# A change to a kernel

A Trainium2 kernel in raw Bass for eight cores. Each change is traced through the code before it is run; then its result is given, and at the end why.

## The inputs

From the reference program:

~~~python
kernel_name = 'mk_prb_d1_jaxref_2048_4272fd'
def setup_inputs(seed: int = 0):
    np.random.seed(seed)
    _w = jnp.asarray
    def _L0_attn_setup():
        import jax, jax.numpy as jnp
        import numpy as np
        HIDDEN = 2048
        HEADS = 16
        HEAD_DIM = HIDDEN // HEADS
        key = jax.random.key(seed)
        ks = jax.random.split(key, 9)
        B, S = (2, 2048)
        x = jax.random.normal(ks[0], (B, S, HIDDEN), dtype=jnp.float32)
        scale = 1.0 / np.sqrt(HIDDEN)
        Wq = jax.random.normal(ks[1], (HIDDEN, HIDDEN), dtype=jnp.float32) * scale
        Wk = jax.random.normal(ks[2], (HIDDEN, HIDDEN), dtype=jnp.float32) * scale
        Wv = jax.random.normal(ks[3], (HIDDEN, HIDDEN), dtype=jnp.float32) * scale
        Wo = jax.random.normal(ks[4], (HIDDEN, HIDDEN), dtype=jnp.float32) * scale
        bq = jnp.zeros((HIDDEN,), dtype=jnp.float32)
        bk = jnp.zeros((HIDDEN,), dtype=jnp.float32)
        bv = jnp.zeros((HIDDEN,), dtype=jnp.float32)
        bo = jnp.zeros((HIDDEN,), dtype=jnp.float32)
        return {'x': x, 'Wq': Wq, 'bq': bq, 'Wk': Wk, 'bk': bk, 'Wv': Wv, 'bv': bv, 'Wo': Wo, 'bo': bo}
    _L0_attn_in = _L0_attn_setup()
    def _L0_ffn_setup():
        import jax, jax.numpy as jnp
        import numpy as np
        TOP_K = 2
        EPS = 1e-06
        key = jax.random.key(seed)
        ks = jax.random.split(key, 5)
        B, S, D, E = (4, 2048, 2048, 8)
        sd = 1.0 / np.sqrt(D)
        return {'x': jax.random.normal(ks[0], (B, S, D), jnp.float32), 'router_w': jax.random.normal(ks[1], (D, E), jnp.float32) * sd, 'router_b': jnp.zeros((E,), jnp.float32), 'expert_w': jax.random.normal(ks[2], (E, D, D), jnp.float32) * sd, 'expert_b': jnp.zeros((E, D), jnp.float32), 'proj_w': jax.random.normal(ks[3], (D, D), jnp.float32) * sd, 'proj_b': jnp.zeros((D,), jnp.float32), 'norm_w': jnp.ones((D,), jnp.float32)}
    _L0_ffn_in = _L0_ffn_setup()
    _d = {
        "L0_attn_x": _L0_attn_in["x"],
        "L0_attn_Wq": _L0_attn_in["Wq"],
        "L0_attn_bq": _L0_attn_in["bq"],
        "L0_attn_Wk": _L0_attn_in["Wk"],
        "L0_attn_bk": _L0_attn_in["bk"],
        "L0_attn_Wv": _L0_attn_in["Wv"],
        "L0_attn_bv": _L0_attn_in["bv"],
        "L0_attn_Wo": _L0_attn_in["Wo"],
        "L0_attn_bo": _L0_attn_in["bo"],
        "L0_ffn_router_w": _L0_ffn_in["router_w"],
        "L0_ffn_router_b": _L0_ffn_in["router_b"],
        "L0_ffn_expert_w": _L0_ffn_in["expert_w"],
        "L0_ffn_expert_b": _L0_ffn_in["expert_b"],
        "L0_ffn_proj_w": _L0_ffn_in["proj_w"],
        "L0_ffn_proj_b": _L0_ffn_in["proj_b"],
        "L0_ffn_norm_w": _L0_ffn_in["norm_w"],
    }
    _x0 = _d["L0_attn_x"]
    _d["L0_attn_x"] = jax.random.normal(jax.random.fold_in(jax.random.key(seed), 1), (8, 2048, 2048), dtype=_x0.dtype)
    del _x0
    return _d
~~~

## The kernel

This version passes the check below. Parts that the changes do not touch are left out, as marked.

~~~python
import numpy as np
import ml_dtypes
from contextlib import ExitStack
import concourse.bass as bass
import concourse.mybir as mybir
from concourse.bass_utils import run_bass_kernel_spmd
F32 = mybir.dt.float32
BF16 = mybir.dt.bfloat16
I32 = mybir.dt.int32
AF = mybir.ActivationFunctionType
ALU = mybir.AluOpType
AX = mybir.AxisListType
PE = mybir.EngineType.PE
NEG = -1e30
S, D, NH, E, HD = 2048, 2048, 16, 8, 128
NT = S // 128
ND = D // 128
NC4 = D // 512
QSCALE = 1.0 / float(np.sqrt(HD))
EPS_LN, EPS_RMS = 1e-5, 1e-6
NS = (2 * S + E * 127) // 128
NV = NC4 * NT
NG = NV + 2 * NH * NC4
def qk_group(n):
    m = n - NV
    chunk, r = divmod(m, 16)
    return NC4 + chunk, r // 4, r % 4, chunk % 2
def by_vector(n):
    return n >= NV and n % 2 == 0
def evicted(n):
    return sum(1 for m in range(n + 1) if by_vector(m) == by_vector(n))
EVICTED = [evicted(n) for n in range(NG)]
XG_AFTER = {NV + 1 + 3 * s: s for s in range(NS)}
NSTEP = NH * NT
PHASES = NC4
PSTEPS = NSTEP // PHASES
MOE_MM = ND + 1
def step_weight(i):
    return 0.5 + 0.325 * (i + 1)
# ... lines 40 to 59 left out
MOE = moe_schedule()
NM = PHASES * NS
FIN = [[m for m, j in MOE[g] if j == MOE_MM - 1] for g in range(NSTEP + 3)]
BEG_STEP = {m: g for g in range(NSTEP) for m, j in MOE[g] if j == 0}
FIN_STEP = {m: g for g in range(NSTEP) for m in FIN[g]}
for _m in range(2, NM):
    assert BEG_STEP[_m] > FIN_STEP[_m - 2]
def banks(g):
    i = g % NT
    if i >= 8:
        return list(range((i + 4) // 4))
    b = 2 * (i % 2)
    return list(range(b, b + (i + 4) // 4))
BANK_FREE = []
_last = {}
for _g in range(NSTEP):
    BANK_FREE.append(max([_last.get(b, 0) for b in banks(_g)]))
    for b in banks(_g):
        _last[b] = _g + 1
def tgroups(g):
    return 1 if g % NT < 8 else 2
TBASE = [sum(tgroups(x) for x in range(g)) for g in range(NSTEP + 1)]
def second_groups(g):
    return sum(1 for x in range(g) if tgroups(x) == 2)
def build_program():
    nc = bass.Bass("TRN2", target_bir_lowering=False)
    def ext(name, shape, dt=F32):
        return nc.dram_tensor(name, shape, dt, kind="ExternalInput").ap()
    def internal(name, shape, dt):
        return nc.dram_tensor(name, shape, dt, kind="Internal").ap()
    dx = ext("x", [S, D])
# ... lines 91 to 96 left out
    dbo, dpb, dnw = ext("bo", [1, D]), ext("pb", [1, D]), ext("nw", [1, D])
# ... lines 98 to 103 left out
    dout = nc.dram_tensor("out", [S, D], F32, kind="ExternalOutput").ap()
    dxn = internal("xn_rows", [S, D], BF16)
# ... lines 106 to 112 left out
    dcat = internal("cat", [NH, 128, S], BF16)
    dz = internal("z", [S, D], F32)
    es = ExitStack()
    def sb(name, shape, dt, where=es, **kw):
        return where.enter_context(nc.sbuf_tensor(name, shape, dt, **kw))
    def ps(name, shape, dt, where):
        return where.enter_context(nc.psum_tensor(name, shape, dt))
# ... lines 120 to 126 left out
    epsr = sb("epsr", [128, 1], F32)
# ... lines 128 to 136 left out
    rrec = sb("rrec", [128, 2], F32)
    ssq = sb("ssq", [128, 2], F32)
    lnv = sb("lnv", [128, 2], F32)
    rstd = sb("rstd", [128, 2], F32)
    es_x = ExitStack()
    xnT = sb("xnT", [128, ND * S], BF16, es_x, side="right")
    xt = [sb(f"xt{i}", [128, D], F32, es_x, side="right") for i in range(2)]
    xn = [sb(f"xn{i}", [128, D], BF16, es_x, side="right") for i in range(2)]
# ... lines 145 to 152 left out
    def rt(name, n, dt=F32):
        return sb("r_" + name, [128, n], dt, es_x, side="right")
# ... lines 155 to 168 left out
    psG = [ps(f"psG{i}", [128, 512], F32, es_p) for i in range(5)]
    es_p.close()
    es_s.close()
    es_x.close()
    es_w = ExitStack()
    W = [sb(f"W{j}", [128, E * 512], BF16, es_w, side="right") for j in range(ND)]
    es_a = ExitStack()
    qt = [sb(f"qt{i}", [128, S], BF16, es_a) for i in range(2)]
    kt = [sb(f"kt{i}", [128, S], BF16, es_a) for i in range(2)]
    vt = [sb(f"vt{i}", [128, S], BF16, es_a) for i in range(2)]
    xgt = [sb(f"xgt{i}", [128, D], BF16, es_a) for i in range(3)]
    pr = [sb(f"pr{i}", [128, S], BF16, es_a) for i in range(2)]
    pt = [sb(f"pt{i}", [128, ND * 256], BF16, es_a) for i in range(2)]
    th = [sb(f"th{i}", [128, 512], F32, es_a) for i in range(2)]
    ys = [sb(f"ys{i}", [128, 512], BF16, es_a) for i in range(3)]
    ot = [sb(f"ot{i}", [128, 256], BF16, es_a) for i in range(2)]
    ebs = [sb(f"ebs{i}", [128, 512], BF16, es_a) for i in range(2)]
    es_q = ExitStack()
    psS = ps("psS", [128, 2048], F32, es_q)
    psP = ps("psP", [128, 1024], BF16, es_q)
    psO = ps("psO", [128, 512], F32, es_q)
    psM = [ps(f"psM{i}", [128, 512], F32, es_q) for i in range(2)]
    es_q.close()
    es_a.close()
    es_e = ExitStack()
    y1 = [sb(f"y1{i}", [128, D], BF16, es_e) for i in range(2)]
    y2 = [sb(f"y2{i}", [128, D], BF16, es_e) for i in range(2)]
    tmp = sb("tmp", [128, D], F32, es_e)
    comb = sb("comb", [128, D], BF16, es_e)
    cT = [sb(f"cT{i}", [128, D], BF16, es_e) for i in range(2)]
    yb = [sb(f"yb{i}", [128, D], F32, es_e) for i in range(2)]
    junk = sb("junk", [128, D], BF16, es_e)
    nwb = sb("nwb", [128, D], BF16, es_e)
    pbb = sb("pbb", [128, D], BF16, es_e)
    es_e.close()
    es_f = ExitStack()
    cat = [sb(f"cat{i}", [128, NH * 256], BF16, es_f) for i in range(2)]
    xf = [sb(f"xf{i}", [128, D], F32, es_f) for i in range(2)]
    zf = [sb(f"zf{i}", [128, D], F32, es_f) for i in range(2)]
    bob = sb("bob", [128, D], BF16, es_f)
    es_f.close()
    es_r = ExitStack()
    psC = [ps(f"psC{i}", [128, 1024], BF16, es_r) for i in range(2)]
    psE = [ps(f"psE{i}", [128, 512], F32, es_r) for i in range(6)]
    es_r.close()
    def sem(name):
        return es.enter_context(nc.semaphore(name))
# ... lines 216 to 220 left out
    d_po = [sem(f"d_po{c}") for c in range(2)]
    d_W = [sem(f"d_W{j}") for j in range(ND)]
    d_q = [sem(f"d_q{i}") for i in range(2)]
    d_k = [sem(f"d_k{i}") for i in range(2)]
    d_v = [sem(f"d_v{i}") for i in range(2)]
    d_xgt = [sem(f"d_xgt{i}") for i in range(3)]
    d_eb = [sem(f"d_eb{i}") for i in range(2)]
    d_y1 = [sem(f"d_y1{i}") for i in range(2)]
    d_y2 = [sem(f"d_y2{i}") for i in range(2)]
    d_yb = [sem(f"d_yb{i}") for i in range(2)]
    d_nw, d_pb, d_bo = sem("d_nw"), sem("d_pb"), sem("d_bo")
    d_cat = [sem(f"d_cat{i}") for i in range(2)]
    d_xf = [sem(f"d_xf{i}") for i in range(2)]
    d_zf = [sem(f"d_zf{i}") for i in range(2)]
    s_xn = [sem(f"s_xn{i}") for i in range(2)]
    s_tok = sem("s_tok")
    s_g = [sem(f"s_g{i}") for i in range(4)]
    s_xg = [sem(f"s_xg{i}") for i in range(2)]
    s_y = [sem(f"s_y{i}") for i in range(3)]
    s_ot = [sem(f"s_ot{i}") for i in range(2)]
    s_z = [sem(f"s_z{i}") for i in range(2)]
    s_out = [sem(f"s_out{i}") for i in range(2)]
    p_xT, p_rt, p_g = sem("p_xT"), sem("p_rt"), sem("p_g")
    p_rank, p_xg = sem("p_rank"), sem("p_xg")
    p_s, p_t, p_pv, p_moe, p_w = sem("p_s"), sem("p_t"), sem("p_pv"), sem("p_moe"), sem("p_w")
    p_c, p_prj, p_o = sem("p_c"), sem("p_prj"), sem("p_o")
    v_ms, v_bn, v_bmu, v_xT, v_dd = sem("v_ms"), sem("v_bn"), sem("v_bmu"), sem("v_xT"), sem("v_dd")
    v_sel, v_slot, v_eo, v_g, v_xg = sem("v_sel"), sem("v_slot"), sem("v_eo"), sem("v_g"), sem("v_xg")
    v_max, v_sc, v_pt, v_y = sem("v_max"), sem("v_sc"), sem("v_pt"), sem("v_y")
    v_comb, v_c, v_prj, v_z, v_out = sem("v_comb"), sem("v_c"), sem("v_prj"), sem("v_z"), sem("v_out")
    a_rs, a_xn, a_xT, a_ex, a_g, a_xg = (sem("a_rs"), sem("a_xn"), sem("a_xT"), sem("a_ex"), sem("a_g"),
                                         sem("a_xg"))
    a_exp, a_th, a_pt, a_o = sem("a_exp"), sem("a_th"), sem("a_pt"), sem("a_o")
    a_tmp, a_c, a_ssq, a_rstd = sem("a_tmp"), sem("a_c"), sem("a_ssq"), sem("a_rstd")
    g_eb, g_y0, g_zx = sem("g_eb"), sem("g_y0"), sem("g_zx")
    def g_sem(n):
        return v_g if by_vector(n) else a_g
    def xnT8(jg, t):
        return xnT.ap().rearrange("p (j t) -> p j t", j=ND)[:, jg * 8:(jg + 1) * 8, t * 128:(t + 1) * 128]
    def three(ap, n):
        return ap.rearrange("p (a b) -> p a b", b=n)
    def pw_rows(j, c):
        return W[j // 2][:, (j % 2) * D + c * 512:(j % 2) * D + (c + 1) * 512]
    def wo_rows(j, c):
        return W[8 + j // 2][:, (j % 2) * D + c * 512:(j % 2) * D + (c + 1) * 512]
    def sync_program(q):
        q.dma_start(out=xt[0][:], in_=dx[0:128, :]).then_inc(d_x[0], 16)
        q.dma_start(out=cb[:], in_=dcb).then_inc(d_c, 16)
        q.dma_start(out=xt[1][:], in_=dx[128:256, :]).then_inc(d_x[1], 16)
        q.dma_start(out=cf[:], in_=dcf).then_inc(d_c, 16)
        q.dma_start(out=cols[:], in_=dcols).then_inc(d_c, 16)
        q.dma_start(out=tokc[:], in_=dtokc).then_inc(d_c, 16)
        q.dma_start(out=s_rb[:], in_=drb.partition_broadcast(128)).then_inc(d_c, 16)
        q.wait_ge(v_ms, 3)
        q.dma_start(out=dtok.rearrange("(p s) o -> p (s o)", p=128), in_=zero[:, 0:NS]).then_inc(d_tz, 16)
        def group_store(n):
            q.wait_ge(g_sem(n), EVICTED[n])
            if n < NV:
                c, t = divmod(n, NT)
                to = dv[t * 128:(t + 1) * 128, c * 512:(c + 1) * 512]
            else:
                chunk, hl, nk, key = qk_group(n)
                h = (chunk - NC4) // 2 * 4 + hl
                to = dqk[key * NH + h, :, nk * 512:(nk + 1) * 512]
            q.dma_start(out=to, in_=gst[n % 4][:]).then_inc(s_g[n % 4], 16)
        for t in range(NT):
            q.wait_ge(a_xn, t + 1)
            if t + 2 < NT:
                q.dma_start(out=xt[t % 2][:], in_=dx[(t + 2) * 128:(t + 3) * 128, :]).then_inc(d_x[t % 2], 16)
            q.dma_start(out=dxn[t * 128:(t + 1) * 128, :], in_=xn[t % 2][:]).then_inc(s_xn[t % 2], 16)
            if t >= 2:
                group_store(t - 2)
        group_store(NT - 2)
        for n in range(NT - 1, NG):
# ... lines 295 to 304 left out
            if n == NV + 80:
# ... lines 306 to 309 left out
                for j in range(8, ND):
                    q.dma_start(out=W[j][:], in_=dwb[j]).then_inc(d_W[j], 16)
        for r in range(4):
            q.wait_ge(s_g[r], 16 * NG // 4)
        for r in range(2):
            q.wait_ge(s_xg[r], 16 * ((NS + 1 - r) // 2))
        def head_load(h):
            b = h % 2
            q.dma_start(out=qt[b][:], in_=dqk[h]).then_inc(d_q[b], 16)
            q.dma_start(out=kt[b][:], in_=dqk[NH + h]).then_inc(d_k[b], 16)
            q.dma_start(out=three(vt[b].ap(), 128),
                        in_=dv[:, h * 128:(h + 1) * 128].rearrange("(t p) d -> p t d", p=128)
                        ).then_inc(d_v[b], 16)
        def xg_load(m):
            q.dma_start(out=xgt[m % 3][:], in_=dxg[m % NS]).then_inc(d_xgt[m % 3], 16)
        head_load(0)
        for j in range(8):
            q.dma_start(out=W[j][:], in_=dwb[j]).then_inc(d_W[j], 16)
        head_load(1)
        for m in range(3):
            xg_load(m)
        for g in range(NSTEP + 3):
            ph, st = divmod(g, PSTEPS)
            if g >= 1:
                for m in FIN[g - 1]:
                    q.wait_ge(v_y, m + 1)
                    s, c = m % NS, m // NS
                    q.dma_start(out=dy[s * 128:(s + 1) * 128, c * 512:(c + 1) * 512], in_=ys[m % 3][:]
                                ).then_inc(s_y[m % 3], 16)
            if g >= 3 and (g - 3) % 2 == 1:
                k = (g - 3) // 2
                h, a = divmod(k, 8)
                q.wait_ge(a_o, k + 1)
                q.dma_start(out=dcat[h, :, a * 256:(a + 1) * 256], in_=ot[k % 2][:]).then_inc(s_ot[k % 2], 16)
            if st == 0 and 0 < ph < PHASES:
                q.wait_ge(d_pc[ph], 16 * ND)
                for j in range(ND):
                    q.wait_ge(p_w, ph * ND - ND + j + 1)
                    q.dma_start(out=W[j][:], in_=dwb[ph * ND + j]).then_inc(d_W[j], 16)
            for m in FIN[g]:
                if m + 3 < NM:
                    q.wait_ge(p_moe, m + 1)
                    xg_load(m + 3)
            if g % NT == 4 and 1 <= g // NT < NH - 1:
                h = g // NT + 1
                q.wait_ge(p_s, (h - 1) * NT)
                q.wait_ge(p_pv, (h - 1) * 8)
                head_load(h)
            if g == FIN_STEP[NM - 1]:
                q.wait_ge(d_po[0], 16 * 8)
                q.wait_ge(d_po[1], 16 * 8)
                for j in range(ND):
                    q.wait_ge(p_w, PHASES * ND - ND + j + 1)
                    q.dma_start(out=W[j][:], in_=dpo[j]).then_inc(d_W[j], 16)
        for t in range(NT):
            q.wait_ge(v_z, t + 1)
            q.dma_start(out=dz[t * 128:(t + 1) * 128, :], in_=yb[t % 2][:]).then_inc(s_z[t % 2], 16)
            if t == NT - 2:
                q.wait_ge(p_c, 2 * NT)
                q.wait_ge(s_ot[0], 16 * NH * 4)
                q.wait_ge(s_ot[1], 16 * NH * 4)
                for b in range(2):
                    q.dma_start(out=three(cat[b].ap(), 256),
                                in_=dcat[:, :, b * 256:(b + 1) * 256].rearrange("h d t -> d h t")
                                ).then_inc(d_cat[b], 16)
        q.wait_ge(s_z[0], 16 * NT // 2)
        q.wait_ge(s_z[1], 16 * NT // 2)
        for t in range(NT):
            if t >= 2:
                q.wait_ge(s_out[t % 2], 16 * (t // 2))
            q.dma_start(out=xf[t % 2][:], in_=dx[t * 128:(t + 1) * 128, :]).then_inc(d_xf[t % 2], 16)
            q.dma_start(out=zf[t % 2][:], in_=dz[t * 128:(t + 1) * 128, :]).then_inc(d_zf[t % 2], 16)
            if t % 2 == 0 and 1 <= t // 2 < 7:
                b = t // 2 + 1
                q.wait_ge(p_o, 8 * NC4 // 4 * 0 + (t // 2) * 2 * NC4)
                q.dma_start(out=three(cat[b % 2].ap(), 256),
                            in_=dcat[:, :, b * 256:(b + 1) * 256].rearrange("h d t -> d h t")
                            ).then_inc(d_cat[b % 2], 16)
            if t >= 1:
                q.wait_ge(v_out, t * NC4)
                q.dma_start(out=dout[(t - 1) * 128:t * 128, :], in_=zf[(t - 1) % 2][:]
                            ).then_inc(s_out[(t - 1) % 2], 16)
        q.wait_ge(v_out, NT * NC4)
        q.dma_start(out=dout[(NT - 1) * 128:, :], in_=zf[(NT - 1) % 2][:]).then_inc(s_out[(NT - 1) % 2], 16)
        q.wait_ge(s_out[0], 16 * NT // 2)
        q.wait_ge(s_out[1], 16 * NT // 2)
    def pool_program(q):
        pieces = iter([(dwb[k], dew[k], d_pc[k // ND]) for k in range(NC4 * ND)]
                      + [(dpo[k], dpw[k], d_po[0]) for k in range(8)]
                      + [(dpo[8 + k], dwo[k], d_po[1]) for k in range(8)])
        def precast(n):
            for _ in range(n):
                to, of, done = next(pieces, (None, None, None))
                if to is not None:
                    q.dma_start(out=to, in_=of).then_inc(done, 16)
        def weights(n):
            if n >= 3:
                q.wait_ge(p_g, 16 * (n - 2))
            of = dwv[n] if n < NC4 else dwqk[n - NC4]
            q.dma_start(out=wr[n % 3][:], in_=of).then_inc(d_wr[n % 3], 16)
        def gather(s):
            if s >= 2:
                q.wait_ge(p_xg, 2 * (s - 1))
            q.indirect_dma_start(out=xgr[s % 2][:], out_offset=None, in_=dxn[:, :],
                                 in_offset=bass.IndirectOffsetOnAxis(ap=idx[:, s:s + 1], axis=0)
                                 ).then_inc(d_xgr[s % 2], 16)
# ... lines 416 to 421 left out
        q.wait_ge(a_xn, NT)
        precast(3)
        q.wait_ge(d_c, 16 * 5)
        q.wait_ge(d_tz, 16)
        q.wait_ge(v_slot, 1)
        for t in range(NT):
            for sl in (sl1, sl2):
                q.indirect_dma_start(out=dtok, out_offset=bass.IndirectOffsetOnAxis(ap=sl[:, t:t + 1], axis=0),
                                     in_=tokc[:, t:t + 1], in_offset=None).then_inc(s_tok, 16)
        precast(5)
        weights(3)
        precast(5)
        weights(4)
        precast(3)
        weights(5)
        q.wait_ge(s_xn[0], 16 * NT // 2)
        q.wait_ge(s_xn[1], 16 * NT // 2)
        q.wait_ge(d_idx, 16)
        for k in range(8):
            for s in range(5 * k, min(5 * k + 5, NS)):
                gather(s)
                precast(1)
            if 6 + k < 12:
                weights(6 + k)
        precast(80)
        for r in range(4):
            q.wait_ge(s_g[r], 16 * NG // 4)
        for r in range(2):
            q.wait_ge(s_xg[r], 16 * ((NS + 1 - r) // 2))
        for b in range(2):
            q.memset(ebs[b][:], 0.0)
        q.drain()
        for c in range(NC4):
            if c >= 2:
                q.wait_ge(p_moe, (c - 1) * NS)
            q.dma_start(out=ebs[c % 2][0:E, :], in_=deb[:, c * 512:(c + 1) * 512]).then_inc(d_eb[c % 2], 16)
        for r in range(3):
            q.wait_ge(s_y[r], 16 * ((NM + 2 - r) // 3))
        q.wait_ge(s_ot[0], 16 * NH * 4)
        q.wait_ge(s_ot[1], 16 * NH * 4)
        def rows(t):
            for y, d_y, sl in ((y1, d_y1, sl1), (y2, d_y2, sl2)):
                q.indirect_dma_start(out=y[t % 2][:], out_offset=None, in_=dy[:, :],
                                     in_offset=bass.IndirectOffsetOnAxis(ap=sl[:, t:t + 1], axis=0)
                                     ).then_inc(d_y[t % 2], 16)
        def residual(t):
            q.dma_start(out=yb[t % 2][:], in_=dxn[t * 128:(t + 1) * 128, :]).then_inc(d_yb[t % 2], 16)
        rows(0)
        residual(0)
        rows(1)
        q.dma_start(out=pbb[:], in_=dpb.partition_broadcast(128)).then_inc(d_pb, 16)
        q.dma_start(out=nwb[:], in_=dnw.partition_broadcast(128)).then_inc(d_nw, 16)
        residual(1)
        q.wait_ge(d_pb, 16)
        for t in range(NT):
            q.wait_ge(d_yb[t % 2], 16 * (t // 2 + 1))
            q.tensor_tensor(yb[t % 2][:], yb[t % 2][:], pbb[:], ALU.add).then_inc(g_y0, 1)
            if t + 2 < NT:
                q.wait_ge(v_comb, t + 1)
                rows(t + 2)
            if 1 <= t < NT - 1:
                q.wait_ge(s_z[(t - 1) % 2], 16 * ((t - 1) // 2 + 1))
                residual(t + 1)
        q.wait_ge(s_z[0], 16 * NT // 2)
        q.wait_ge(s_z[1], 16 * NT // 2)
        q.wait_ge(a_rstd, NT)
        q.dma_start(out=bob[:], in_=dbo.partition_broadcast(128)).then_inc(d_bo, 16)
        q.wait_ge(d_bo, 16)
        for t in range(NT):
            q.wait_ge(d_xf[t % 2], 16 * (t // 2 + 1))
            q.wait_ge(d_zf[t % 2], 16 * (t // 2 + 1))
            q.tensor_tensor(zf[t % 2][:], zf[t % 2][:], bob[:], ALU.add)
            q.drain()
            q.tensor_tensor(zf[t % 2][:], zf[t % 2][:], xf[t % 2][:], ALU.add).then_inc(g_zx, 1)
    def pe_program(q):
        q.wait_ge(d_c, 16 * 5)
        def transpose8(to, of, jg):
            for u in range(8):
                j = jg * 8 + u
                mm = q.transpose(to[:, u * 128:(u + 1) * 128], of[:, j * 128:(j + 1) * 128], ident)
            return mm
        def xn_transposes(t):
            q.wait_ge(a_xn, t + 1)
            for jg in range(2):
                if t:
                    q.wait_ge(v_xT if jg == 0 else a_xT, t)
                transpose8(psT[jg], xn[t % 2], jg).then_inc(p_xT, 1)
        def begin_group(n):
            if n >= 5:
                q.wait_ge(g_sem(n - 5), EVICTED[n - 5])
        def v_group(n):
            c, t = divmod(n, NT)
            begin_group(n)
            for j in range(ND):
                mm = q.matmul(psG[n % 5][:, :], xnT[:, j * S + t * 128:j * S + (t + 1) * 128],
                              wr[c % 3][:, j * 512:(j + 1) * 512], start=j == 0, stop=j == ND - 1)
            mm.then_inc(p_g, 1)
# ... lines 519 to 563 left out
        def load_expert(m):
            place[m] = nc.values_load(eoff[0:1, m % NS:m % NS + 1], engines=[PE], min_val=0,
                                      max_val=(E - 1) * 512,
                                      skip_runtime_bounds_check_because="seven is the largest expert kept")
        def moe(units):
            for m, j in units:
# ... lines 570 to 579 left out
                if s == 0 and j < ND:
                    q.wait_ge(d_W[j], 16 * (ph + 1))
                if j == ND:
                    if s == 0:
# ... lines 584 to 626 left out
        def values(k):
# ... lines 628 to 632 left out
            if k:
                q.wait_ge(a_o, k)
            if a == 0:
                q.wait_ge(d_v[h % 2], 16 * (h // 2 + 1))
# ... lines 637 to 642 left out
        for g in range(NSTEP + 2):
# ... lines 644 to 656 left out
            else:
                moe(u[n // 3:])
        q.wait_ge(a_o, NSTEP // 2)
        q.wait_ge(v_y, NM)
        def comb_transposes(t):
            q.wait_ge(v_comb, t + 1)
            for jg in range(2):
                if t:
                    q.wait_ge(v_c if jg == 0 else a_c, t)
                transpose8(psC[jg], comb, jg).then_inc(p_c, 1)
        comb_transposes(0)
        for j in range(8):
            q.wait_ge(d_W[j], 16 * (PHASES + 1))
        for t in range(NT):
            if t + 1 < NT:
                comb_transposes(t + 1)
            q.wait_ge(v_c, t + 1)
            q.wait_ge(a_c, t + 1)
            for c in range(NC4):
                n = t * NC4 + c
                if n >= 6:
                    q.wait_ge(v_prj, n - 5)
                for j in range(ND):
                    mm = q.matmul(psE[n % 6][:, :], cT[t % 2][:, j * 128:(j + 1) * 128], pw_rows(j, c),
                                  start=j == 0, stop=j == ND - 1)
                mm.then_inc(p_prj, 1)
        for j in range(8, ND):
            q.wait_ge(d_W[j], 16 * (PHASES + 1))
        for t in range(NT):
            if t % 2 == 0:
                q.wait_ge(d_cat[t // 2 % 2], 16 * (t // 4 + 1))
            for c in range(NC4):
                n = NT * NC4 + t * NC4 + c
                if n - 6 < NT * NC4:
                    q.wait_ge(v_prj, n - 5)
                else:
                    q.wait_ge(v_out, n - 5 - NT * NC4)
                for j in range(ND):
                    mm = q.matmul(psE[n % 6][:, :],
                                  cat[t // 2 % 2][:, j * 256 + (t % 2) * 128:j * 256 + (t % 2 + 1) * 128],
                                  wo_rows(j, c), start=j == 0, stop=j == ND - 1)
                mm.then_inc(p_o, 1)
    def vector_program(q):
        q.memset(epsc[:], EPS_LN).then_inc(v_ms, 1)
        q.memset(epsr[:], EPS_RMS).then_inc(v_ms, 1)
        q.memset(zero[:], 0).then_inc(v_ms, 1)
        q.wait_ge(d_c, 16 * 5)
        q.tensor_scalar_mul(bqs[:], cols[:, 0:NH], QSCALE)
        def xT_out(t):
            q.wait_ge(p_xT, 2 * t + 1)
            q.tensor_copy(xnT8(0, t), three(psT[0].ap(), 128)).then_inc(v_xT, 1)
        for t in range(NT):
            b = t % 2
# ... lines 710 to 720 left out
        xT_out(NT - 1)
        def wide(ap):
            return ap.unsqueeze(2).to_broadcast([128, NT, E])
        def across(ap):
            return ap.unsqueeze(1).to_broadcast([128, NT, E])
        def pick(of, mx, oh):
            q.tensor_reduce(mx[:], three(of[:], E), AX.X, ALU.max)
            q.drain()
            q.tensor_tensor(three(eq[:], E), three(of[:], E), wide(mx[:]), ALU.is_equal)
            q.drain()
            q.tensor_tensor(three(cc[:], E), three(eq[:], E), across(c_w8), ALU.mult)
            q.drain()
            q.tensor_reduce(rr[:], three(cc[:], E), AX.X, ALU.max)
            q.drain()
            q.tensor_tensor(three(oh[:], E), three(cc[:], E), wide(rr[:]), ALU.is_equal)
            q.drain()
# ... lines 737 to 742 left out
        pick(l2, mx2, oh2)
        q.tensor_tensor(msel[:], oh1[:], oh2[:], ALU.add).then_inc(v_sel, 1)
        q.tensor_tensor(dd[:], mx2[:], mx1[:], ALU.subtract).then_inc(v_dd, 1)
        q.memset(acc[:, 0:E], 0.0)
# ... lines 747 to 812 left out
        for g in range(NSTEP + 2):
# ... lines 814 to 826 left out
            if 1 <= g <= NSTEP:
# ... lines 828 to 832 left out
                q.tensor_copy(three(pt[k % 2].ap(), 256)[:, 0:n, r * 128:(r + 1) * 128],
                              three(psP[:, 0:n * 128], 128)).then_inc(v_pt, 1)
            if g < NSTEP:
                b = g % 2
# ... lines 837 to 841 left out
        def combine(t):
            q.wait_ge(a_tmp, t + 1)
            q.wait_ge(d_y2[t % 2], 16 * (t // 2 + 1))
            if t:
                q.wait_ge(p_c, 2 * t)
            q.scalar_tensor_tensor(comb[:], y2[t % 2][:], wt2[:, t:t + 1], tmp[:], ALU.mult, ALU.add
                                   ).then_inc(v_comb, 1)
            q.wait_ge(p_c, 2 * t + 1)
            if t >= 2:
                q.wait_ge(p_prj, (t - 1) * NC4)
            q.tensor_copy(cT[t % 2][:, 0:1024], psC[0][:]).then_inc(v_c, 1)
        combine(0)
        q.wait_ge(d_nw, 16)
        for t in range(NT):
            if t + 1 < NT:
                combine(t + 1)
            q.wait_ge(g_y0, t + 1)
            for c in range(NC4):
                n = t * NC4 + c
                q.wait_ge(p_prj, n + 1)
                q.tensor_tensor(yb[t % 2][:, c * 512:(c + 1) * 512], yb[t % 2][:, c * 512:(c + 1) * 512],
                                psE[n % 6][:, :], ALU.add).then_inc(v_prj, 1)
            q.wait_ge(a_rstd, t + 1)
            q.drain()
            q.scalar_tensor_tensor(yb[t % 2][:], yb[t % 2][:], rstd[:, t % 2:t % 2 + 1], nwb[:], ALU.mult, ALU.mult
                                   ).then_inc(v_z, 1)
        for t in range(NT):
            q.wait_ge(g_zx, t + 1)
            for c in range(NC4):
                n = NT * NC4 + t * NC4 + c
                q.wait_ge(p_o, t * NC4 + c + 1)
                q.tensor_tensor(zf[t % 2][:, c * 512:(c + 1) * 512], zf[t % 2][:, c * 512:(c + 1) * 512],
                                psE[n % 6][:, :], ALU.add).then_inc(v_out, 1)
    def scalar_program(q):
        def xT_out(t):
            q.wait_ge(p_xT, 2 * t + 2)
            q.copy(xnT8(1, t), three(psT[1].ap(), 128)).then_inc(a_xT, 1)
        def v_out(n):
            q.wait_ge(p_g, n + 1)
            if n >= 4:
                q.wait_ge(s_g[n % 4], 16 * (n // 4))
            q.copy(gst[n % 4][:], psG[n % 5][:, :]).then_inc(a_g, 1)
        q.wait_ge(v_ms, 2)
        for t in range(NT):
# ... lines 886 to 888 left out
            q.drain()
            q.activation(rsig[:, b:b + 1], lnv[:, b:b + 1], AF.Exp, scale=-0.5).then_inc(a_rs, 1)
            if t:
                xT_out(t - 1)
# ... lines 893 to 903 left out
        q.wait_ge(v_dd, 1)
        q.activation(ex[:], dd[:], AF.Exp).then_inc(a_ex, 1)
        for n in range(NT, NG):
            if n < NV:
                v_out(n)
            elif not by_vector(n):
# ... lines 910 to 912 left out
                q.wait_ge(s_g[n % 4], 16 * (n // 4))
                bias = cols[:, NH + h:NH + h + 1] if key else bqs[:, h:h + 1]
                q.activation(gst[n % 4][:], psG[n % 5][:, :], AF.Identity, bias=bias,
                             scale=1.0 if key else QSCALE).then_inc(a_g, 1)
            if n in XG_AFTER:
                s = XG_AFTER[n]
                q.wait_ge(p_xg, 2 * s + 2)
                if s >= 2:
                    q.wait_ge(s_xg[s % 2], 16 * (s // 2))
                q.copy(xgst[s % 2][:, 1024:2048], psT[1][:]).then_inc(a_xg, 1)
        for g in range(NSTEP + 2):
            i = g % NT
            if g:
                for m in FIN[g - 1]:
                    q.wait_ge(p_moe, m + 1)
                    if m >= 2:
                        q.wait_ge(v_y, m - 1)
                    q.activation(th[m % 2][:], psM[m % 2][:, :], AF.Tanh, scale=0.5).then_inc(a_th, 1)
            if g < NSTEP:
                b = g % 2
                o = banks(g)[0] * 512
                q.wait_ge(v_max, g + 1)
                if g >= 2:
                    q.wait_ge(p_t, TBASE[g - 1])
                q.activation(pr[b][:, 0:(i + 1) * 128], psS[:, o:o + (i + 1) * 128], AF.Exp, bias=nmax[:, b:b + 1],
                             accum_out=rsum[:, b:b + 1]).then_inc(a_exp, 1)
            if 1 <= g <= NSTEP and tgroups(g - 1) == 2:
                k, r = divmod(g - 1, 2)
                n = (g - 1) % NT + 1 - 8
                q.wait_ge(p_t, TBASE[g - 1] + 2)
                if k >= 2 and r == 0:
                    q.wait_ge(p_pv, k - 1)
                q.copy(three(pt[k % 2].ap(), 256)[:, 8:8 + n, r * 128:(r + 1) * 128],
                       three(psP[:, 0:n * 128], 128)).then_inc(a_pt, 1)
            if g >= 2 and (g - 2) % 2 == 1:
                k = (g - 2) // 2
                h = k // 8
                q.wait_ge(p_pv, k + 1)
                if k >= 2:
                    q.wait_ge(s_ot[k % 2], 16 * (k // 2))
                q.activation(ot[k % 2][:], psO[:, 0:256], AF.Identity, bias=cols[:, 2 * NH + h:2 * NH + h + 1]
                             ).then_inc(a_o, 1)
        def scaled(t):
            q.wait_ge(d_y1[t % 2], 16 * (t // 2 + 1))
            if t:
                q.wait_ge(v_comb, t)
            q.activation(tmp[:], y1[t % 2][:], AF.Copy, scale=wt1[:, t:t + 1]).then_inc(a_tmp, 1)
            q.wait_ge(p_c, 2 * t + 2)
            if t >= 2:
                q.wait_ge(p_prj, (t - 1) * NC4)
            q.copy(cT[t % 2][:, 1024:2048], psC[1][:]).then_inc(a_c, 1)
        scaled(0)
        for t in range(NT):
            b = t % 2
            if t + 1 < NT:
                scaled(t + 1)
            q.wait_ge(v_prj, (t + 1) * NC4)
            q.drain()
            q.activation(junk[:], yb[b][:], AF.Square, accum_out=ssq[:, b:b + 1])
            q.drain()
            q.activation(lnv[:, b:b + 1], ssq[:, b:b + 1], AF.Ln, scale=1.0 / D, bias=epsr[:])
            q.drain()
            q.activation(rstd[:, b:b + 1], lnv[:, b:b + 1], AF.Exp, scale=-0.5).then_inc(a_rstd, 1)
    with nc.Block() as block:
        block.tensor(pe_program)
        block.vector(vector_program)
        block.scalar(scalar_program)
        block.sync(sync_program)
        block.gpsimd(pool_program)
    es_w.close()
    es.close()
    return nc
def _consts():
# ... lines 986 to 998 left out
def _chunks(w):
    return np.ascontiguousarray(w.reshape(ND, 128, NC4, 512).transpose(2, 1, 0, 3)).reshape(NC4, 128, ND * 512)
def make_weights(W):
    cb, cf, tok = _consts()
    q, k = _chunks(W["Wq"].T), _chunks(W["Wk"].T)
    ew = W["ew"].reshape(E, ND, 128, NC4, 512).transpose(3, 1, 2, 0, 4)
    def rows(w):
        return np.ascontiguousarray(w.reshape(8, 2, 128, D).transpose(0, 2, 1, 3)).reshape(8, 128, 2 * D)
    return {
# ... lines 1008 to 1020 left out
def kernel(L0_attn_x, L0_attn_Wq, L0_attn_bq, L0_attn_Wk, L0_attn_bk,
# ... lines 1022 to 1025 left out
    W = dict(
# ... lines 1027 to 1051 left out
~~~

## The check

Each version is built for the chip and then run in the instruction-level simulator with its race detector on. The run must end, and the outputs must be finite and agree with the reference within bounds. A version can fail by a data race, a semaphore race, a deadlock, NaN or inf, wrong values, a read of memory that it has not written, or a refusal by the build. The simulator fills memory that was never written with NaN and refuses most reads of bytes that still belong to an earlier tile.

## Change 1, to the kernel above

~~~diff
--- before.py
+++ after.py
@@ -138,6 +138,7 @@
     ssq = sb("ssq", [128, 2], F32)
     lnv = sb("lnv", [128, 2], F32)
     rstd = sb("rstd", [128, 2], F32)
+    bob = sb("bob", [128, D], BF16)
     es_x = ExitStack()
     xnT = sb("xnT", [128, ND * S], BF16, es_x, side="right")
     xt = [sb(f"xt{i}", [128, D], F32, es_x, side="right") for i in range(2)]
@@ -177,12 +178,12 @@
     kt = [sb(f"kt{i}", [128, S], BF16, es_a) for i in range(2)]
     vt = [sb(f"vt{i}", [128, S], BF16, es_a) for i in range(2)]
     xgt = [sb(f"xgt{i}", [128, D], BF16, es_a) for i in range(3)]
+    th = [sb(f"th{i}", [128, 512], F32, es_a) for i in range(2)]
+    ys = [sb(f"ys{i}", [128, 512], BF16, es_a) for i in range(3)]
+    ebs = [sb(f"ebs{i}", [128, 512], BF16, es_a) for i in range(2)]
     pr = [sb(f"pr{i}", [128, S], BF16, es_a) for i in range(2)]
     pt = [sb(f"pt{i}", [128, ND * 256], BF16, es_a) for i in range(2)]
-    th = [sb(f"th{i}", [128, 512], F32, es_a) for i in range(2)]
-    ys = [sb(f"ys{i}", [128, 512], BF16, es_a) for i in range(3)]
     ot = [sb(f"ot{i}", [128, 256], BF16, es_a) for i in range(2)]
-    ebs = [sb(f"ebs{i}", [128, 512], BF16, es_a) for i in range(2)]
     es_q = ExitStack()
     psS = ps("psS", [128, 2048], F32, es_q)
     psP = ps("psP", [128, 1024], BF16, es_q)
@@ -190,23 +191,26 @@
     psM = [ps(f"psM{i}", [128, 512], F32, es_q) for i in range(2)]
     es_q.close()
     es_a.close()
+    es_b = ExitStack()
+    yb = [sb(f"yb{i}", [128, D], F32, es_b) for i in range(3)]
     es_e = ExitStack()
     y1 = [sb(f"y1{i}", [128, D], BF16, es_e) for i in range(2)]
     y2 = [sb(f"y2{i}", [128, D], BF16, es_e) for i in range(2)]
     tmp = sb("tmp", [128, D], F32, es_e)
     comb = sb("comb", [128, D], BF16, es_e)
     cT = [sb(f"cT{i}", [128, D], BF16, es_e) for i in range(2)]
-    yb = [sb(f"yb{i}", [128, D], F32, es_e) for i in range(2)]
     junk = sb("junk", [128, D], BF16, es_e)
     nwb = sb("nwb", [128, D], BF16, es_e)
     pbb = sb("pbb", [128, D], BF16, es_e)
     es_e.close()
     es_f = ExitStack()
     cat = [sb(f"cat{i}", [128, NH * 256], BF16, es_f) for i in range(2)]
-    xf = [sb(f"xf{i}", [128, D], F32, es_f) for i in range(2)]
-    zf = [sb(f"zf{i}", [128, D], F32, es_f) for i in range(2)]
-    bob = sb("bob", [128, D], BF16, es_f)
+    xf, zf = [], []
+    for i in range(2):
+        xf.append(sb(f"xf{i}", [128, D], F32, es_f))
+        zf.append(sb(f"zf{i}", [128, D], F32, es_f))
     es_f.close()
+    es_b.close()
     es_r = ExitStack()
     psC = [ps(f"psC{i}", [128, 1024], BF16, es_r) for i in range(2)]
     psE = [ps(f"psE{i}", [128, 512], F32, es_r) for i in range(6)]
@@ -227,7 +231,7 @@
     d_eb = [sem(f"d_eb{i}") for i in range(2)]
     d_y1 = [sem(f"d_y1{i}") for i in range(2)]
     d_y2 = [sem(f"d_y2{i}") for i in range(2)]
-    d_yb = [sem(f"d_yb{i}") for i in range(2)]
+    d_yb = [sem(f"d_yb{i}") for i in range(3)]
     d_nw, d_pb, d_bo = sem("d_nw"), sem("d_pb"), sem("d_bo")
     d_cat = [sem(f"d_cat{i}") for i in range(2)]
     d_xf = [sem(f"d_xf{i}") for i in range(2)]
@@ -238,7 +242,7 @@
     s_xg = [sem(f"s_xg{i}") for i in range(2)]
     s_y = [sem(f"s_y{i}") for i in range(3)]
     s_ot = [sem(f"s_ot{i}") for i in range(2)]
-    s_z = [sem(f"s_z{i}") for i in range(2)]
+    s_z = [sem(f"s_z{i}") for i in range(3)]
     s_out = [sem(f"s_out{i}") for i in range(2)]
     p_xT, p_rt, p_g = sem("p_xT"), sem("p_rt"), sem("p_g")
     p_rank, p_xg = sem("p_rank"), sem("p_xg")
@@ -336,11 +340,6 @@
                     s, c = m % NS, m // NS
                     q.dma_start(out=dy[s * 128:(s + 1) * 128, c * 512:(c + 1) * 512], in_=ys[m % 3][:]
                                 ).then_inc(s_y[m % 3], 16)
-            if g >= 3 and (g - 3) % 2 == 1:
-                k = (g - 3) // 2
-                h, a = divmod(k, 8)
-                q.wait_ge(a_o, k + 1)
-                q.dma_start(out=dcat[h, :, a * 256:(a + 1) * 256], in_=ot[k % 2][:]).then_inc(s_ot[k % 2], 16)
             if st == 0 and 0 < ph < PHASES:
                 q.wait_ge(d_pc[ph], 16 * ND)
                 for j in range(ND):
@@ -361,36 +360,46 @@
                 for j in range(ND):
                     q.wait_ge(p_w, PHASES * ND - ND + j + 1)
                     q.dma_start(out=W[j][:], in_=dpo[j]).then_inc(d_W[j], 16)
-        for t in range(NT):
+        def cat_load(b):
+            q.dma_start(out=three(cat[b % 2].ap(), 256),
+                        in_=dcat[:, :, b * 256:(b + 1) * 256].rearrange("h d t -> d h t")
+                        ).then_inc(d_cat[b % 2], 16)
+        def x_load(t):
+            q.dma_start(out=xf[t % 2][:], in_=dx[t * 128:(t + 1) * 128, :]).then_inc(d_xf[t % 2], 16)
+        def z_load(t):
+            q.dma_start(out=zf[t % 2][:], in_=dz[t * 128:(t + 1) * 128, :]).then_inc(d_zf[t % 2], 16)
+        def z_store(t):
             q.wait_ge(v_z, t + 1)
-            q.dma_start(out=dz[t * 128:(t + 1) * 128, :], in_=yb[t % 2][:]).then_inc(s_z[t % 2], 16)
-            if t == NT - 2:
-                q.wait_ge(p_c, 2 * NT)
-                q.wait_ge(s_ot[0], 16 * NH * 4)
-                q.wait_ge(s_ot[1], 16 * NH * 4)
-                for b in range(2):
-                    q.dma_start(out=three(cat[b].ap(), 256),
-                                in_=dcat[:, :, b * 256:(b + 1) * 256].rearrange("h d t -> d h t")
-                                ).then_inc(d_cat[b], 16)
-        q.wait_ge(s_z[0], 16 * NT // 2)
-        q.wait_ge(s_z[1], 16 * NT // 2)
-        for t in range(NT):
-            if t >= 2:
-                q.wait_ge(s_out[t % 2], 16 * (t // 2))
-            q.dma_start(out=xf[t % 2][:], in_=dx[t * 128:(t + 1) * 128, :]).then_inc(d_xf[t % 2], 16)
-            q.dma_start(out=zf[t % 2][:], in_=dz[t * 128:(t + 1) * 128, :]).then_inc(d_zf[t % 2], 16)
-            if t % 2 == 0 and 1 <= t // 2 < 7:
-                b = t // 2 + 1
-                q.wait_ge(p_o, 8 * NC4 // 4 * 0 + (t // 2) * 2 * NC4)
-                q.dma_start(out=three(cat[b % 2].ap(), 256),
-                            in_=dcat[:, :, b * 256:(b + 1) * 256].rearrange("h d t -> d h t")
-                            ).then_inc(d_cat[b % 2], 16)
-            if t >= 1:
-                q.wait_ge(v_out, t * NC4)
-                q.dma_start(out=dout[(t - 1) * 128:t * 128, :], in_=zf[(t - 1) % 2][:]
-                            ).then_inc(s_out[(t - 1) % 2], 16)
-        q.wait_ge(v_out, NT * NC4)
-        q.dma_start(out=dout[(NT - 1) * 128:, :], in_=zf[(NT - 1) % 2][:]).then_inc(s_out[(NT - 1) % 2], 16)
+            q.dma_start(out=dz[t * 128:(t + 1) * 128, :], in_=yb[t % 3][:]).then_inc(s_z[t % 3], 16)
+        for t in range(NT - 2):
+            z_store(t)
+        q.wait_ge(v_comb, NT)
+        q.wait_ge(s_ot[0], 16 * NH * 4)
+        q.wait_ge(s_ot[1], 16 * NH * 4)
+        cat_load(0)
+        cat_load(1)
+        x_load(0)
+        q.wait_ge(p_c, 2 * NT)
+        q.wait_ge(p_prj, (NT - 1) * NC4)
+        q.wait_ge(s_z[0], 16)
+        z_load(0)
+        z_store(NT - 2)
+        z_store(NT - 1)
+        for r in range(3):
+            q.wait_ge(s_z[r], 16 * ((NT + 2 - r) // 3))
+        x_load(1)
+        z_load(1)
+        for t in range(1, NT + 1):
+            q.wait_ge(v_out, t * NC4)
+            q.dma_start(out=dout[(t - 1) * 128:t * 128, :], in_=zf[(t - 1) % 2][:]
+                        ).then_inc(s_out[(t - 1) % 2], 16)
+            if t + 1 < NT:
+                x_load(t + 1)
+                q.wait_ge(s_out[(t - 1) % 2], 16 * ((t + 1) // 2))
+                z_load(t + 1)
+            if t % 2 == 0 and t // 2 + 1 < 8:
+                q.wait_ge(p_o, t * NC4)
+                cat_load(t // 2 + 1)
         q.wait_ge(s_out[0], 16 * NT // 2)
         q.wait_ge(s_out[1], 16 * NT // 2)
     def pool_program(q):
@@ -430,20 +439,19 @@
                                      in_=tokc[:, t:t + 1], in_offset=None).then_inc(s_tok, 16)
         precast(5)
         weights(3)
-        precast(5)
+        precast(4)
         weights(4)
-        precast(3)
+        precast(4)
         weights(5)
+        q.dma_start(out=bob[:], in_=dbo.partition_broadcast(128)).then_inc(d_bo, 16)
         q.wait_ge(s_xn[0], 16 * NT // 2)
         q.wait_ge(s_xn[1], 16 * NT // 2)
         q.wait_ge(d_idx, 16)
         for k in range(8):
             for s in range(5 * k, min(5 * k + 5, NS)):
                 gather(s)
-                precast(1)
             if 6 + k < 12:
                 weights(6 + k)
-        precast(80)
         for r in range(4):
             q.wait_ge(s_g[r], 16 * NG // 4)
         for r in range(2):
@@ -455,42 +463,47 @@
             if c >= 2:
                 q.wait_ge(p_moe, (c - 1) * NS)
             q.dma_start(out=ebs[c % 2][0:E, :], in_=deb[:, c * 512:(c + 1) * 512]).then_inc(d_eb[c % 2], 16)
+            for j in range(ND):
+                q.wait_ge(d_W[j], 16 * (c + 1))
+            precast(ND)
         for r in range(3):
             q.wait_ge(s_y[r], 16 * ((NM + 2 - r) // 3))
-        q.wait_ge(s_ot[0], 16 * NH * 4)
-        q.wait_ge(s_ot[1], 16 * NH * 4)
         def rows(t):
             for y, d_y, sl in ((y1, d_y1, sl1), (y2, d_y2, sl2)):
                 q.indirect_dma_start(out=y[t % 2][:], out_offset=None, in_=dy[:, :],
                                      in_offset=bass.IndirectOffsetOnAxis(ap=sl[:, t:t + 1], axis=0)
                                      ).then_inc(d_y[t % 2], 16)
         def residual(t):
-            q.dma_start(out=yb[t % 2][:], in_=dxn[t * 128:(t + 1) * 128, :]).then_inc(d_yb[t % 2], 16)
+            q.dma_start(out=yb[t % 3][:], in_=dxn[t * 128:(t + 1) * 128, :]).then_inc(d_yb[t % 3], 16)
+        def with_bias(t):
+            q.wait_ge(d_yb[t % 3], 16 * (t // 3 + 1))
+            q.tensor_tensor(yb[t % 3][:], yb[t % 3][:], pbb[:], ALU.add).then_inc(g_y0, 1)
         rows(0)
+        rows(1)
+        q.wait_ge(a_o, NSTEP // 2)
         residual(0)
-        rows(1)
+        q.wait_ge(s_ot[0], 16 * NH * 4)
+        q.wait_ge(s_ot[1], 16 * NH * 4)
         q.dma_start(out=pbb[:], in_=dpb.partition_broadcast(128)).then_inc(d_pb, 16)
         q.dma_start(out=nwb[:], in_=dnw.partition_broadcast(128)).then_inc(d_nw, 16)
         residual(1)
+        residual(2)
         q.wait_ge(d_pb, 16)
-        for t in range(NT):
-            q.wait_ge(d_yb[t % 2], 16 * (t // 2 + 1))
-            q.tensor_tensor(yb[t % 2][:], yb[t % 2][:], pbb[:], ALU.add).then_inc(g_y0, 1)
+        with_bias(0)
+        for t in range(NT):
+            if t + 1 < NT:
+                with_bias(t + 1)
             if t + 2 < NT:
                 q.wait_ge(v_comb, t + 1)
                 rows(t + 2)
-            if 1 <= t < NT - 1:
-                q.wait_ge(s_z[(t - 1) % 2], 16 * ((t - 1) // 2 + 1))
-                residual(t + 1)
-        q.wait_ge(s_z[0], 16 * NT // 2)
-        q.wait_ge(s_z[1], 16 * NT // 2)
-        q.wait_ge(a_rstd, NT)
-        q.dma_start(out=bob[:], in_=dbo.partition_broadcast(128)).then_inc(d_bo, 16)
+            if t >= 1 and t + 2 < NT:
+                q.wait_ge(s_z[(t - 1) % 3], 16 * ((t - 1) // 3 + 1))
+                residual(t + 2)
         q.wait_ge(d_bo, 16)
         for t in range(NT):
-            q.wait_ge(d_xf[t % 2], 16 * (t // 2 + 1))
             q.wait_ge(d_zf[t % 2], 16 * (t // 2 + 1))
             q.tensor_tensor(zf[t % 2][:], zf[t % 2][:], bob[:], ALU.add)
+            q.wait_ge(d_xf[t % 2], 16 * (t // 2 + 1))
             q.drain()
             q.tensor_tensor(zf[t % 2][:], zf[t % 2][:], xf[t % 2][:], ALU.add).then_inc(g_zx, 1)
     def pe_program(q):
@@ -668,12 +681,12 @@
         for j in range(8):
             q.wait_ge(d_W[j], 16 * (PHASES + 1))
         for t in range(NT):
-            if t + 1 < NT:
-                comb_transposes(t + 1)
             q.wait_ge(v_c, t + 1)
             q.wait_ge(a_c, t + 1)
             for c in range(NC4):
                 n = t * NC4 + c
+                if c == 2 and t + 1 < NT:
+                    comb_transposes(t + 1)
                 if n >= 6:
                     q.wait_ge(v_prj, n - 5)
                 for j in range(ND):
@@ -846,25 +859,37 @@
                 q.wait_ge(p_c, 2 * t)
             q.scalar_tensor_tensor(comb[:], y2[t % 2][:], wt2[:, t:t + 1], tmp[:], ALU.mult, ALU.add
                                    ).then_inc(v_comb, 1)
+        def cT_out(t):
             q.wait_ge(p_c, 2 * t + 1)
             if t >= 2:
                 q.wait_ge(p_prj, (t - 1) * NC4)
             q.tensor_copy(cT[t % 2][:, 0:1024], psC[0][:]).then_inc(v_c, 1)
+        def projected(t, c):
+            n = t * NC4 + c
+            q.wait_ge(p_prj, n + 1)
+            q.tensor_tensor(yb[t % 3][:, c * 512:(c + 1) * 512], yb[t % 3][:, c * 512:(c + 1) * 512],
+                            psE[n % 6][:, :], ALU.add).then_inc(v_prj, 1)
+        def normed(t):
+            q.wait_ge(a_rstd, t + 1)
+            q.drain()
+            q.scalar_tensor_tensor(yb[t % 3][:], yb[t % 3][:], rstd[:, t % 2:t % 2 + 1], nwb[:], ALU.mult, ALU.mult
+                                   ).then_inc(v_z, 1)
         combine(0)
+        cT_out(0)
         q.wait_ge(d_nw, 16)
         for t in range(NT):
             if t + 1 < NT:
                 combine(t + 1)
             q.wait_ge(g_y0, t + 1)
-            for c in range(NC4):
-                n = t * NC4 + c
-                q.wait_ge(p_prj, n + 1)
-                q.tensor_tensor(yb[t % 2][:, c * 512:(c + 1) * 512], yb[t % 2][:, c * 512:(c + 1) * 512],
-                                psE[n % 6][:, :], ALU.add).then_inc(v_prj, 1)
-            q.wait_ge(a_rstd, t + 1)
-            q.drain()
-            q.scalar_tensor_tensor(yb[t % 2][:], yb[t % 2][:], rstd[:, t % 2:t % 2 + 1], nwb[:], ALU.mult, ALU.mult
-                                   ).then_inc(v_z, 1)
+            projected(t, 0)
+            if t:
+                normed(t - 1)
+            projected(t, 1)
+            if t + 1 < NT:
+                cT_out(t + 1)
+            projected(t, 2)
+            projected(t, 3)
+        normed(NT - 1)
         for t in range(NT):
             q.wait_ge(g_zx, t + 1)
             for c in range(NC4):
@@ -920,7 +945,7 @@
                 if s >= 2:
                     q.wait_ge(s_xg[s % 2], 16 * (s // 2))
                 q.copy(xgst[s % 2][:, 1024:2048], psT[1][:]).then_inc(a_xg, 1)
-        for g in range(NSTEP + 2):
+        for g in range(NSTEP + 3):
             i = g % NT
             if g:
                 for m in FIN[g - 1]:
@@ -944,7 +969,12 @@
                     q.wait_ge(p_pv, k - 1)
                 q.copy(three(pt[k % 2].ap(), 256)[:, 8:8 + n, r * 128:(r + 1) * 128],
                        three(psP[:, 0:n * 128], 128)).then_inc(a_pt, 1)
-            if g >= 2 and (g - 2) % 2 == 1:
+            if g >= 3 and (g - 3) % 2 == 1:
+                k = (g - 3) // 2
+                h, a = divmod(k, 8)
+                q.wait_ge(a_o, k + 1)
+                q.dma_start(out=dcat[h, :, a * 256:(a + 1) * 256], in_=ot[k % 2][:]).then_inc(s_ot[k % 2], 16)
+            if 2 <= g < NSTEP + 2 and (g - 2) % 2 == 1:
                 k = (g - 2) // 2
                 h = k // 8
                 q.wait_ge(p_pv, k + 1)
@@ -957,22 +987,28 @@
             if t:
                 q.wait_ge(v_comb, t)
             q.activation(tmp[:], y1[t % 2][:], AF.Copy, scale=wt1[:, t:t + 1]).then_inc(a_tmp, 1)
+        def cT_out(t):
             q.wait_ge(p_c, 2 * t + 2)
             if t >= 2:
                 q.wait_ge(p_prj, (t - 1) * NC4)
             q.copy(cT[t % 2][:, 1024:2048], psC[1][:]).then_inc(a_c, 1)
         scaled(0)
-        for t in range(NT):
-            b = t % 2
+        cT_out(0)
+        scaled(1)
+        for t in range(NT + 1):
+            if t:
+                b = (t - 1) % 2
+                q.wait_ge(v_prj, t * NC4)
+                q.drain()
+                q.activation(junk[:], yb[(t - 1) % 3][:], AF.Square, accum_out=ssq[:, b:b + 1])
+                q.drain()
+                q.activation(lnv[:, b:b + 1], ssq[:, b:b + 1], AF.Ln, scale=1.0 / D, bias=epsr[:])
+                q.drain()
+                q.activation(rstd[:, b:b + 1], lnv[:, b:b + 1], AF.Exp, scale=-0.5).then_inc(a_rstd, 1)
+            if t + 2 < NT:
+                scaled(t + 2)
             if t + 1 < NT:
-                scaled(t + 1)
-            q.wait_ge(v_prj, (t + 1) * NC4)
-            q.drain()
-            q.activation(junk[:], yb[b][:], AF.Square, accum_out=ssq[:, b:b + 1])
-            q.drain()
-            q.activation(lnv[:, b:b + 1], ssq[:, b:b + 1], AF.Ln, scale=1.0 / D, bias=epsr[:])
-            q.drain()
-            q.activation(rstd[:, b:b + 1], lnv[:, b:b + 1], AF.Exp, scale=-0.5).then_inc(a_rstd, 1)
+                cT_out(t + 1)
     with nc.Block() as block:
         block.tensor(pe_program)
         block.vector(vector_program)
~~~

### Trace

1. Hunks in order.
 - `bob` moves into `es` (4096 B per partition).
 - In `es_a`, `th`, `ys` and `ebs` move ahead of `pr`, `pt`, `ot`.
 - `yb` becomes three buffers in a new `es_b`, held across `es_e` and `es_f`; `xf`/`zf` alternate.
 - `d_yb` and `s_z` become three semaphores each.
 - sync: the `dcat` store leaves; the tail is rewritten.
 - pool: precasts move into the `c` loop, the `bob` load is early, the residual ring has three slots, the `s_ot` waits move, the `d_xf` wait moves.
 - PE: `comb_transposes(t + 1)` moves to `c == 2`.
 - vector and scalar: the tail is software-pipelined, and scalar issues the `dcat` store.

2. New offsets from the `es` end. `es_a`: qt 0-8192, kt to 16384, vt to 24576, xgt to 36864, th to 40960, ys to 44032, ebs to 46080, pr to 54272, pt to 70656, ot to 71680. `es_b`: yb0 0-8192, yb1 to 16384, yb2 to 24576. `es_e`: y1 24576-32768, y2 to 40960, tmp to 49152, comb to 53248, cT0 to 57344, cT1 to 61440, junk to 65536, nwb to 69632, pbb to 73728. `es_f`: cat0 = y1, cat1 = y2, xf0 = tmp, zf0 = comb + cT0, xf1 = cT1 + junk, zf1 = nwb + pbb.

3. Space. The left peak was 71680 B, now 73728 B plus `bob` 4096 B: growth 6144 B. With W at 131072 B, the rest of `es` has about 212800 - 73728 - 4096 - 131072, about 3900 B. Its declarations are mostly left out, so the total cannot be formed. The printed ones are small columns of tens to hundreds of bytes; no printed line shows overflow.

4. Moved `dcat` store. `ot` k is written on scalar at g = 2k + 3 and stored at g = 2k + 4 behind `q.wait_ge(a_o, k + 1)`; k = 0 at g = 4, k = 127 at g = 258, which `range(NSTEP + 3)` includes. Overwriting `ot[k % 2]` waits `s_ot` for k - 2, issued at g = 2k by the same engine. FIN has NSTEP + 3 entries, so `FIN[g - 1]` at 258 is in range. ScalarE may issue a plain DMA. No self-block.

5. Precast counts. Printed early calls give 3 + 5 + 4 + 4 = 16, phase 0's pieces; part of the pool program is left out, but any call there only makes pieces earlier. The `c` loop adds 16 four times: 80 in all. Can it deadlock? c = 0 waits `d_W` ≥ 16, loaded from phase 0 pieces, then casts phase 1; sync at g = 64 waits `d_pc[1]`, loads, `d_W` reaches 32; c = 1 casts phase 2; c = 2 waits `p_moe` ≥ 39, loads ebs 0, then `d_W` ≥ 48; c = 3 waits `p_moe` ≥ 78 and `d_W` ≥ 64, then casts the 16 projection pieces that sync's `d_po` waits need. Each wait's producer is upstream. The next `d_W` increment cannot start until pool has passed, so each threshold has one source.

6. Pool `rows(0)`, `rows(1)` now run without the `s_ot` waits. They write y1, y2 over xgt and th. All `s_y` counts imply every `v_y`, hence every `p_moe` and every th read. Safe. `residual(0)` writes over qt after `a_o` ≥ 128, which implies the last `p_pv`; matmuls complete in program order, so qt, kt and vt reads are done. nwb and pbb cover pt1 and ot, and both follow the `s_ot` waits.

7. `tmp` covers ys, ebs and pr0. `scaled(0)` waits `d_y1[0]`, whose DMA followed all `s_y`, and scalar has itself waited `p_pv` ≥ 128 at g = 257, so the transposes of pr are finished. comb follows `a_tmp`; cT follows `p_c`, which follows PE's `a_o` wait. Junk over pt comes later still.

8. yb ring. `residual(t + 2)` uses slot (t - 1) % 3 and waits `s_z[(t - 1) % 3]` ≥ 16((t - 1)//3 + 1): t = 1 waits store 0, t = 13 waits store 12 (slot 0, value 80). `with_bias(t)` waits 16(t//3 + 1) with one load per slot in flight. A store needs `v_z`, so Square and the final multiply have finished with the slot.

9. Could the pipelined tail form a cycle? t = 0: vector `combine(1)` needs `a_tmp` 2 (scalar `scaled(1)`, needing `v_comb` 1); `projected(0, 0..1)` needs PE n = 0, 1; `cT_out(1)` needs PE's transposes at c = 2, needing `v_comb` 2. Scalar meanwhile does `scaled(2)`, needing `rows(2)` from pool t = 0 after `v_comb` 1, then `cT_out(1)`. t = 1: `combine(2)` needs `p_c` 4, issued; PE n = 4 needs `v_c` 2 and `a_c` 2, both from t = 0; `normed(0)` needs `a_rstd` 1 and scalar has `v_prj` 4. Pool t = 1 waits store 0, which needs only `normed(0)`, itself needing `g_y0` 2 from pool t = 0. A middle trip t = 7 repeats this, PE n = 30 waiting only `v_prj` 25. Last: t = 15 has no transposes and scalar's trip 16 waits `v_prj` 64. No cycle.

10. Reuse in that tail. comb is overwritten after `p_c` 2t; cT[t % 2] after `p_prj` 4(t - 1); psC after `v_c`/`a_c`. rstd[b] for tile t + 1 is written after `v_prj` 4(t + 2), later in VectorE's FIFO than `normed(t - 1)`, its last reader. `normed` retains a drain and sits behind `a_rstd`.

11. Sync's tail. After `v_comb` ≥ 16, cat0/cat1 overwrite y1/y2 and xf0 overwrites tmp: their last readers are `scaled(15)` and `combine(15)`, both covered. `z_load(0)` overwrites comb and cT0: `p_c` ≥ 32 closes comb; `p_prj` ≥ 60 closes tile 14, the last even one. dz rows 0-127 are closed by `s_z[0]` ≥ 16: later stores in that slot follow `residual(3)`, which waited for the same value. That `p_prj` value does not depend on stores 14 or 15, so sync is not stuck.

12. Final counts 6, 5, 5 match 16 tiles over three slots. After them xf1 overwrites cT1 and junk, zf1 overwrites nwb and pbb: `v_z` = 16 implies `a_rstd` 16, all projections and all `g_y0`.

13. Output loop. t = 1: `v_out` 4, store 0, `x_load(2)` over xf0, already consumed because `v_out` follows `g_zx`; `z_load(2)` waits `s_out[0]` ≥ 16. t = 2: `s_out[1]` ≥ 16. t = 14: `s_out[1]` ≥ 112, the seventh odd store. Cat loads at t = 2..12 wait `p_o` 4t: block 2 replaces cat0 after tiles 0 and 1. On pool, bob is added after `d_zf` and `d_bo`, xf after `d_xf` and a drain.

14. The riskiest access is the early `z_load(0)`, closed by `q.wait_ge(p_prj, (NT - 1) * NC4)` with `p_c` and `s_z[0]`. The space sum is the residual doubt; the left-out `es` lines cannot be judged. Every traced place closes, so a pass is expected.

Verdict before the run: it passes the check (chance of passing: 83 in 100).

### Result

The version passed the check. It also gave the right result on a Trainium2 chip.

## Why change 1 passed

A near version failed with a data race:

~~~text
RaceCondition: Single-core race (core 0)
WRITE(tmp) without proper synchronization with prior op READ(ot0) that updates s_ot0 to 1024, but this WRITE only waited on s_ot0 >= 1008. The prior op is SDMA packets on HWDGE queue of Activation (qActDynamicHW) engines 0,1,2,3,4,5,6,7,8,9,10,11,12,13,14,15 (#126 on engine 0).
Prior Instruction I-28078 : ACT DMACopy out=[dt.bfloat16@cat_set+3933696:[[2048, 128], [1, 256]]] in=[dt.bfloat16@ot0_set:[[256, 128], [1, 256]]] queue=qActDynamicHW mode=Copy oob_is_err=True cce_op=AluOpType.bypass single_packet=False ant_dge_precooked=True  update:S[s_ot0]+=16
[cut]
~~~

From that version to this one:

~~~diff
--- before.py
+++ after.py
@@ -182,7 +182,7 @@
     ys = [sb(f"ys{i}", [128, 512], BF16, es_a) for i in range(3)]
     ebs = [sb(f"ebs{i}", [128, 512], BF16, es_a) for i in range(2)]
-    ot = [sb(f"ot{i}", [128, 256], BF16, es_a) for i in range(2)]
     pr = [sb(f"pr{i}", [128, S], BF16, es_a) for i in range(2)]
     pt = [sb(f"pt{i}", [128, ND * 256], BF16, es_a) for i in range(2)]
+    ot = [sb(f"ot{i}", [128, 256], BF16, es_a) for i in range(2)]
     es_q = ExitStack()
     psS = ps("psS", [128, 2048], F32, es_q)
@@ -483,4 +483,6 @@
         q.wait_ge(a_o, NSTEP // 2)
         residual(0)
+        q.wait_ge(s_ot[0], 16 * NH * 4)
+        q.wait_ge(s_ot[1], 16 * NH * 4)
         q.dma_start(out=pbb[:], in_=dpb.partition_broadcast(128)).then_inc(d_pb, 16)
         q.dma_start(out=nwb[:], in_=dnw.partition_broadcast(128)).then_inc(d_nw, 16)
~~~

The easiest break is the last store from `ot`. Scalar issues it at g = 256 for k = 126 and g = 258 for k = 127, and nothing later on scalar waits for it. The old `s_ot` waits ahead of `rows(0)` are gone, so early tail writes are no longer ordered after those stores.

In the near version `ot` stood before `pr`, at bytes 46080 to 47104, inside `tmp` at 40960 to 49152. `scaled(0)` writes `tmp` on scalar, whose last wait on that semaphore came before writing `ot` k = 126: `16 * (k // 2)` = 1008. The store of k = 126 raises `s_ot0` to 1024. That is the message's pair: WRITE(tmp), READ(ot0), 1008 against 1024.

Here `ot` comes last, at 70656 to 71680, under `pbb` (69632 to 73728). Pool loads `pbb` after `q.wait_ge(s_ot[0], 16 * NH * 4)` and its twin, 1024 each, the full count of 64 stores. `tmp` now covers `ys`, `ebs` and part of `pr0`.

The code and the message decide it; the DMA page agrees that only the full count shows a DMA's data has landed. In the original kernel the waits stood before `rows(0)`, and no tail tile lay over `ot` at all: it held bytes 68608 to 69632, while `es_e` ended at 65536 and `es_f` at 53248. No run is shown that moves only `ot`, without the waits.

The trace in hindsight. The forecast was right. Step 6 decided it: `pbb` lands on `ot` behind the `s_ot` waits; steps 4 and 7 place the stores and `tmp`. Step 14 ranked `z_load(0)` above this access.

Step 3 is false in "small columns of tens to hundreds of bytes": `epsr`, `rrec`, `ssq`, `lnv` and `rstd` take 4 or 8 bytes per partition. Step 9 is false in "PE n = 30 waiting only `v_prj` 25": at `c == 2` the PE first runs `comb_transposes(8)`, waiting `v_comb` 9, `v_c` 8 and `a_c` 8. No cycle follows, since `combine(8)` precedes `projected(7, 0)`.

Steps 3 and 5 leaned on left-out lines; the build and the run settle space and the precast waits.

To carry over. When buffers are reordered in a reused region and a DMA's completion wait is moved later, list which new tile covers the DMA's source and check that its first writer, on whichever engine, is ordered after the final count, not the previous one.
